# A change to a kernel

A Trainium2 kernel in raw Bass. Each change is traced through the code before it is run; then its result is given, and at the end why.

## The inputs

The reference program's inputs, by name, type and shape:

~~~text
L0_attn_x: float32 [8, 512, 128]
L0_attn_Q_w: float32 [16, 128, 64]
L0_attn_Q_b: float32 [16, 64]
L0_attn_K_w: float32 [16, 128, 64]
L0_attn_K_b: float32 [16, 64]
L0_attn_V_w: float32 [16, 128, 64]
L0_attn_V_b: float32 [16, 64]
L0_attn_O_w: float32 [16, 64, 128]
L0_attn_O_b: float32 [128]
L0_ffn_Wg: float32 [4, 128, 4]
L0_ffn_bg: float32 [4, 4]
L0_ffn_W1: float32 [4, 128, 512]
L0_ffn_b1: float32 [4, 512]
L0_ffn_W2: float32 [4, 512, 128]
L0_ffn_b2: float32 [4, 128]
L0_c: float32 [8, 128]
L0_wmod: float32 [128, 768]
~~~

## The kernel

This version passes the check below. Parts that the changes do not touch are left out, as marked.

~~~python
from contextlib import ExitStack
import concourse.bass as bass
from concourse import mybir
from concourse.alu_op_type import AluOpType as ALU
ACT = mybir.ActivationFunctionType
F32 = mybir.dt.float32
F32R = mybir.dt.float32r
AX_X = mybir.AxisListType.X
P = 128
EPS = 1e-5
NEG = -1.0e30
BIG = 3.0e38
def adaln_block(nc, ins, out):
    x_d, qw_d, qb_d, kw_d, kb_d, vw_d, vb_d, ow_d, ob_d, wg_d, bg_d, w1_d, b1_d, w2_d, b2_d, c_d, wmod_d = ins
    B, S, D = x_d.shape
    H, _, DH = qw_d.shape
    R, _, E = wg_d.shape
    F = w1_d.shape[2]
    TILES = S // P
    PAIRS = H // 2
    FC = F // P
    SCALE = float(DH) ** -0.5
    assert D == P and DH == 64 and S == 512 and TILES == 4 and H == 16 and E == 4
    P_OFF = [P * (i * (i + 1) // 2) for i in range(TILES + 1)]
    P_COLS = P_OFF[TILES]
    PT_OFF = [0, 512, 896, 1152]
    PT_COLS = 1280
    CHUNKS = [
        ([(i, 0) for i in range(4)], 0),
        ([(i, 1) for i in range(1, 4)], 512),
        ([(2, 2), (3, 2), (3, 3)], 896),
    ]
    ITEMS = [
        [("k", 2, 0), ("v", 3, 0)],
        [("q", 3, 0)],
        [("k", 3, 0)],
        [("q", 4, 0), ("v", 4, 0)],
        [("k", 4, 0)],
        [("q", 5, 0), ("v", 5, 0)],
        [("k", 5, 0)],
        [("q", 6, 0), ("v", 6, 0)],
        [("k", 6, 0), ("v", 7, 0)],
        [("q", 7, 0), ("h2", 0, -1)],
        [("k", 7, 0), ("h", 0, 1)],
        [("q", 0, 1)],
        [("k", 0, 1), ("v", 0, 1)],
        [("q", 1, 1), ("v", 1, 1)],
        [("k", 1, 1)],
        [("q", 2, 1), ("v", 2, 1)],
    ]
    ORDER = {
        "pe": (
            [("scores", 0), ("turn", 0), ("turn", 1), ("items", 0), ("scores", 1), ("values", 0), ("turn", 2), ("items", 1),
             ("project", 0)],
            [("scores", 0), ("turn", 0), ("turn", 1), ("items", 0), ("scores", 1), ("values", 0), ("turn", 2), ("items", 1)],
        ),
        "act": (
            [("turn", 0), ("scores", 0), ("items", 0), ("scores", 1), ("items", 1)],
            [("turn", 0), ("scores", 0), ("items", 0), ("scores", 1), ("items", 1), ("values", 0)],
        ),
        "dve": (
            [("scores", 0), ("inverse", 0), ("turn", 1), ("items", 0), ("scores", 1), ("turn", 2), ("items", 1)],
            [("scores", 0), ("inverse", 0), ("turn", 1), ("items", 0), ("scores", 1), ("turn", 2), ("items", 1)],
        ),
    }
    TILE_ORDER = ((0, 3), (1, 2))
    AT = {
        "project6": 0, "project7": 2, "gate": 3, "add": 4, "moments2": 4,
        "root2": 7, "normal2": 7, "moments1": 6, "root1": 7, "normal1": 8,
    }
    FLAT = [(step, item) for step in range(H) for item in ITEMS[step]]
    assert len(FLAT) % 2 == 0
    H_STEP = next(step for step, item in FLAT if item[0] == "h")
    def there(b):
        return not isinstance(b, int) or 0 <= b < B
    with ExitStack() as whole:
        def sb(ctx, name, shape, dt=F32):
            return ctx.enter_context(nc.sbuf_tensor(name, shape, dt))
        def sem(name):
            return whole.enter_context(nc.semaphore(name))
        x_sb = sb(whole, "x_sb", [P, B * TILES * D])
        cur_all = sb(whole, "cur_all", [P, B * S])
        w1_raw = sb(whole, "w1_raw", [P, E * F])
        w2_raw = sb(whole, "w2_raw", [P, E * FC * D])
        ident = sb(whole, "ident", [P, P])
        modT = sb(whole, "modT", [P, 6, B])
        biasT = sb(whole, "biasT", [P, 48])
        wg_sb = sb(whole, "wg_sb", [P, R * E])
        bg_sb = sb(whole, "bg_sb", [P, R, TILES, E])
        NB1 = E * FC
        QB, KB, B1, B2, OB = 0, PAIRS, 2 * PAIRS, 2 * PAIRS + NB1, 2 * PAIRS + NB1 + E
        VB = OB + 1
        NROWS = VB + PAIRS
        earlier = sb(whole, "earlier", [P, E, E])
        ps = [whole.enter_context(nc.psum_tensor(f"bank{i}", [P, 512], F32)) for i in range(8)]
# ... lines 96 to 103 left out
        w_names = ["wq", "wk", "wv", "wo"]
        w_hi = {"wo": sb(whole, "wo_hi", [P, H * DH], F32R)}
        w_lo = {"wo": sb(whole, "wo_lo", [P, H * DH], F32R)}
        norm2 = sb(whole, "norm2", [P, TILES * D])
        gated = sb(whole, "gated", [P, S])
        att = [sb(whole, f"att{i}", [P, S]) for i in range(2)]
        att_hi = [sb(whole, f"att_hi{i}", [P, S], F32R) for i in range(2)]
        att_lo = [sb(whole, f"att_lo{i}", [P, S], F32R) for i in range(2)]
        bn2 = sb(whole, "bn2", [P, TILES, 6])
        mv2 = sb(whole, "mv2", [P, TILES, 2])
        ve2 = sb(whole, "ve2", [P, TILES])
        rstd2 = sb(whole, "rstd2", [P, TILES])
        minus_half = sb(whole, "minus_half", [P, TILES])
        with ExitStack() as ctx:
            for n in ("wq", "wk", "wv"):
                w_hi[n] = sb(ctx, n + "_hi", [P, H * DH], F32R)
                w_lo[n] = sb(ctx, n + "_lo", [P, H * DH], F32R)
            v_sb = [sb(ctx, f"v_sb{i}", [P, TILES, H // 2 * DH]) for i in range(2)]
            prob = sb(ctx, "prob", [P, 4, P_COLS])
            neg_s = [sb(ctx, f"neg_s{n}", [P, 2, (n + 1) * 256]) for n in range(2)]
            pt = [sb(ctx, f"pt{i}", [P, PT_COLS]) for i in range(4)]
            q_hi = [sb(ctx, f"q_hi{i}", [P, S], F32R) for i in range(2)]
            q_lo = [sb(ctx, f"q_lo{i}", [P, S], F32R) for i in range(2)]
            k_hi = [sb(ctx, f"k_hi{i}", [P, S], F32R) for i in range(2)]
            k_lo = [sb(ctx, f"k_lo{i}", [P, S], F32R) for i in range(2)]
            h_f = gated
            h_hi = sb(ctx, "h_hi", [P, S], F32R)
            h_lo = sb(ctx, "h_lo", [P, S], F32R)
            norm1 = sb(ctx, "norm1", [P, TILES * D])
            mask = sb(ctx, "mask", [P, S])
            negmax = sb(ctx, "negmax", [P, 2, TILES])
            sums = sb(ctx, "sums", [P, 4, TILES])
            rinv = sb(ctx, "rinv", [P, 4, TILES])
            bn1 = sb(ctx, "bn1", [P, TILES, 6])
            mv1 = sb(ctx, "mv1", [P, TILES, 2])
            ve1 = sb(ctx, "ve1", [P, TILES])
            rstd1 = sb(ctx, "rstd1", [P, TILES])
            raw = {n: prob[:, i, 0:H * DH] for i, n in enumerate(w_names)}
            wmod_raw = cur_all[:, 0:6 * D]
            c_sb = cur_all[0:B, 1024:1024 + D]
            c_act = cur_all[0:B, 1152:1152 + D]
            c_tanh = cur_all[0:B, 1280:1280 + D]
            siluT = cur_all[:, 1408:1408 + B]
            rows = cur_all[0:NROWS, 1536:1536 + P]
            ga_pos = cur_all[:, 1792:1792 + 2 * B]
            ga_neg = cur_all[:, 1856:1856 + 2 * B]
        su_const = sem("su_const")
        su_tanh = sem("su_tanh")
        su_dve = sem("su_dve")
        su_pe = sem("su_pe")
        f_const = sem("f_const")
# ... lines 155 to 157 left out
        pe_item = {n: sem("pe_" + n) for n in ("q", "k", "v", "h", "h2")}
        pe_s = sem("pe_s")
# ... lines 160 to 163 left out
        act_item = {n: sem("act_" + n) for n in ("q", "k", "v", "h")}
# ... lines 165 to 167 left out
        dve_item = {n: sem("dve_" + n) for n in ("q", "k", "v", "h", "h2")}
# ... lines 169 to 182 left out
        pool_alo = sem("pool_alo")
        pool_rstd1 = sem("pool_rstd1")
        pool_rstd2 = sem("pool_rstd2")
        def after(eng, s, n):
            if not isinstance(n, int) or n > 0:
                eng.wait_ge(s, n)
        def nth(kind, index, b):
            per_row = {"q": PAIRS, "k": PAIRS, "v": 2 * TILES, "h": 1, "h2": 1}[kind]
            return b * per_row + index + 1
        def bank_of(n):
            return ps[n % 2]
        def bank_free(eng, n, b):
            back = n - 2
            while True:
                step, (kind, index, rel) = FLAT[back % len(FLAT)]
                row = b + rel + (back // len(FLAT))
                if there(row):
                    break
                back -= 2
                if back < -2 * len(FLAT):
                    return
            after(eng, act_item["v"] if kind == "v" else dve_item[kind], nth(kind, index, row))
        first = {}
        for n, (step, item) in enumerate(FLAT):
            first.setdefault(step, n)
        def items(b, u):
            return [(first[u] + i, kind, index, b + rel)
                    for i, (kind, index, rel) in enumerate(ITEMS[u]) if there(b + rel)]
        def scored(b, u):
            pair = u // 2 + 1 + u % 2
            return (b, pair) if pair < PAIRS else (b + 1, pair - PAIRS)
        def scored_before(b, u):
            return scored(b, u - 1) if u else scored(b - 1, H - 1)
        def tile_count(b, pair, i, h):
            half = 0 if i in TILE_ORDER[1] else 1
            return ((b * PAIRS + pair) * 2 + half) * 4 + TILE_ORDER[1 - half].index(i) * 2 + h
        def half_count(b, pair, u):
            return (b * PAIRS + pair) * 2 + 1 - u % 2
        def weighted(b, u):
            return (b, u // 2 - 1) if u >= 2 else (b - 1, PAIRS - 1)
        ROWS = 2
        UNITS = ROWS * E
        PAIRED = B // ROWS
        ACT_SPLITS, POOL_SPLITS = (0, 1), (2, 3)
# ... lines 227 to 276 left out
        cw_dram = nc.dram_tensor("expert_weights", (ROWS, E, S), F32, kind="Internal").ap()
# ... lines 278 to 280 left out
        GATE = 11
        LAST = UNITS - 1
        def loops(eng, body):
            body(0, 0, 0, True, False)
            with eng.Fori(0, PAIRED - 1) as pb:
                with eng.Fori(1, R - 1) as r:
                    body(pb, r, pb * R + r, False, False)
                body(pb, R - 1, pb * R + R - 1, False, True)
                body(pb + 1, 0, pb * R + R, True, False)
            with eng.Fori(1, R - 1) as r:
                body(PAIRED - 1, r, r + (PAIRED - 1) * R, False, False)
            body(PAIRED - 1, R - 1, PAIRED * R - 1, False, True)
        block = whole.enter_context(nc.Block())
        @block.sync
        def _(sp):
# ... lines 296 to 299 left out
            def load_weights(n, d):
                sp.dma_start(raw[n].rearrange("p (h d) -> p h d", d=DH), d.rearrange("h m d -> m h d")).then_inc(ld_w[n], 16)
            load_weights("wq", qw_d)
            load_weights("wk", kw_d)
            sp.dma_start(rows[QB:QB + PAIRS, :], qb_d.rearrange("(n two) d -> n (two d)", two=2)).then_inc(ld_bias, 16)
            sp.dma_start(rows[KB:KB + PAIRS, :], kb_d.rearrange("(n two) d -> n (two d)", two=2)).then_inc(ld_bias, 16)
            sp.dma_start(rows[B1:B1 + NB1, :], b1_d.rearrange("e (c f) -> (e c) f", f=P)).then_inc(ld_bias, 16)
            sp.dma_start(rows[B2:B2 + E, :], b2_d).then_inc(ld_bias, 16)
# ... lines 308 to 320 left out
            def spread(k, q):
                sp.wait_ge(act_cwT, q * ROWS + k + 1)
                sp.dma_start(cw_dram[k], cwT[k][:, :]).then_inc(cw_out, 16)
                sp.wait_ge(cw_out, (q * ROWS + k) * 16 + 16)
                for e in range(E):
                    sp.dma_start(cwb[k][:, e, :], cw_dram[k, e].partition_broadcast(P)).then_inc(cw_in[k][e], 16)
            def store(k, pb):
                row = pb * ROWS + k
                sp.wait_ge(dve_res, row + 1)
                sp.dma_start(out_v[bass.ds(row, 1)].rearrange("b p t d -> p (b t) d"),
                             x_sb[:, bass.ds(row * S, S)].rearrange("p (t d) -> p t d", d=D)).then_inc(stored, 16)
            def body(pb, r, q, first, last):
                spread(0, q)
                if first and there(pb - 1):
                    store(1, pb - 1)
                spread(1, q)
                if last:
                    store(0, pb)
# ... lines 339 to 342 left out
        def _(pe):
            def three(out_ap, lhs_hi, lhs_lo, rhs_hi, rhs_lo, start=True, stop=True):
                nc.tensor.matmul(out_ap, lhs_hi, rhs_hi, start=start, stop=False)
                nc.tensor.matmul(out_ap, lhs_hi, rhs_lo, start=False, stop=False)
                return nc.tensor.matmul(out_ap, lhs_lo, rhs_hi, start=False, stop=stop)
            pe.wait_ge(su_const, 4)
            pe.wait_ge(su_dve, 1)
            nc.tensor.transpose(ps[2][:, 128:128 + B], c_act, ident[0:B, 0:B]).then_inc(su_pe, 1)
            pe.wait_ge(su_dve, 2)
            pe.wait_ge(ld_wmod, 16)
            for j in range(6):
                last = nc.tensor.matmul(ps[3][:, j * B:(j + 1) * B], wmod_raw[:, j * D:(j + 1) * D], siluT, start=True, stop=True)
            last.then_inc(su_pe, 1)
            def item(b, n, kind, index, row):
                bank_free(pe, n, b)
                bank = bank_of(n)
                if kind in ("q", "k", "v") and index == 0 and isinstance(row, int) and row == 0:
                    pe.wait_ge(pool_wlo if kind == "v" else dve_wlo, 2 if kind == "k" else 1)
                if kind in ("q", "k"):
                    if kind == "q" and index == 0:
                        pe.wait_ge(pool_hlo, row + 1)
                    w = slice(index * P, (index + 1) * P)
                    name = "w" + kind
                    three(bank[:, :], w_hi[name][:, w], w_lo[name][:, w], h_hi[:, :], h_lo[:, :]).then_inc(pe_item[kind], 1)
                if kind == "v":
                    half, t = divmod(index, TILES)
                    tok, cols = slice(t * P, (t + 1) * P), slice(half * 512, (half + 1) * 512)
                    three(bank[:, :], h_hi[:, tok], h_lo[:, tok], w_hi["wv"][:, cols], w_lo["wv"][:, cols]).then_inc(pe_item[kind], 1)
                if kind in ("h", "h2"):
                    turn_normal(kind, row, bank)
            def scores(b, pair, i):
                if i == TILE_ORDER[1][0]:
                    after(pe, dve_item["q"], nth("q", pair, b))
                    after(pe, dve_item["k"], nth("k", pair, b))
                after(pe, dve_min, tile_count(b, pair, i, 0))
                tok, keys = slice(i * P, (i + 1) * P), slice(0, max(256, (i + 1) * P))
                for n, (q, k) in enumerate(((q_hi, k_hi), (q_hi, k_lo), (q_lo, k_hi))):
                    for h in range(2):
                        half = slice(DH * h, DH * (h + 1))
                        last = nc.tensor.matmul(ps[2 + h][:, keys], q[pair % 2][half, tok], k[pair % 2][half, keys],
                                                start=(n == 0), stop=(n == 2))
                        if n == 2:
                            last.then_inc(pe_s, 1)
            def values(b, pair, part):
                if part == 0:
                    if pair % (PAIRS // 2) == 0:
                        after(pe, act_item["v"], nth("v", TILES * (pair * 2 // PAIRS) + TILES - 1, b))
                    after(pe, act_pt, (b * PAIRS + pair) * 2 + 2)
                    after(pe, act_att, b * PAIRS + pair)
                else:
                    after(pe, dve_pt, (b * PAIRS + pair) * 4 + 4)
                for j in ((0,) if part == 0 else (1, 2, 3)):
                    for h in range(2):
                        head = pair * 2 + h
                        v = slice(head % (H // 2) * DH, (head % (H // 2) + 1) * DH)
                        last = nc.tensor.matmul(ps[6][h * DH:(h + 1) * DH, j * P:S], v_sb[head * 2 // H][:, j, v],
                                                pt[head % 4][:, PT_OFF[j]:PT_OFF[j] + S - j * P],
                                                start=(j == 0), stop=(j == 3))
                if part == 1:
                    last.then_inc(pe_pv, 1)
            def turn(b, u, c):
                if c == 0:
                    after(pe, pool_prob, (b * PAIRS + u // 2) * 2 + 2)
                if c == 2:
                    after(pe, act_pt, b * H + u + 1)
                else:
                    after(pe, dve_pt, (b * H + u) * 2 + c - 1)
                bank = ps[4 + (u * 3 + c) % 2]
                for z, (i, j) in enumerate(CHUNKS[c][0]):
                    col = P_OFF[i] + j * P
                    last = nc.tensor.transpose(bank[:, z * P:(z + 1) * P], prob[:, u % 4, col:col + P], ident[:, :])
                last.then_inc(pe_t, 1)
            def project(b, pair):
                after(pe, pool_alo, b * PAIRS + pair + 1)
                if pair == 0:
                    after(pe, dve_x1, b)
                    if isinstance(b, int) and b == 0:
                        pe.wait_ge(pool_wlo, 2)
                w = slice(pair * D, (pair + 1) * D)
                three(ps[7][:, :], w_hi["wo"][:, w], w_lo["wo"][:, w], att_hi[pair % 2][:, :], att_lo[pair % 2][:, :],
                      start=(pair == 0), stop=(pair == PAIRS - 1)).then_inc(pe_o, 1)
            def turn_gated(row):
                after(pe, dve_y, row + 1)
                for t in range(TILES):
                    tok = slice(t * P, (t + 1) * P)
                    last = nc.tensor.transpose(ps[7][:, tok], gated[:, tok], ident[:, :])
                last.then_inc(pe_yt, 1)
            def turn_normal(kind, row, bank):
                after(pe, dve_norm1 if kind == "h" else dve_norm2, row + 1)
                src = norm1 if kind == "h" else norm2
                for t in range(TILES):
                    tok = slice(t * P, (t + 1) * P)
                    last = nc.tensor.transpose(bank[:, tok], src[:, tok], ident[:, :])
                last.then_inc(pe_item[kind], 1)
            def step(b, u):
                if u == AT["add"] and there(b - 1):
                    turn_gated(b - 1)
                todo = items(b, u)
                for part, i in ORDER["pe"][u % 2]:
                    if part == "scores" and there(scored(b, u)[0]):
                        scores(*scored(b, u), TILE_ORDER[u % 2][i])
                    if part == "turn" and there(b):
                        turn(b, u, i)
                    if part == "values" and there(weighted(b, u)[0]):
                        values(*weighted(b, u), u % 2)
                    if part == "items":
                        for what in (todo[1:] if i else todo[:1]):
                            item(b, *what)
                    if part == "project":
                        if u == AT["project6"] and there(b - 1):
                            project(b - 1, PAIRS - 2)
                        if u == AT["project7"] and there(b - 1):
                            project(b - 1, PAIRS - 1)
                        if u >= 4 and u % 2 == 0 and there(b):
                            project(b, (u - 4) // 2)
            for u in range(6, H_STEP + 1):
                step(-1, u)
            pe.wait_ge(ld_bias, 16 * 6)
            nc.tensor.transpose(ps[2][:, 0:NROWS], rows, ident[0:NROWS, 0:NROWS]).then_inc(su_pe, 1)
            for u in range(H_STEP + 1, H):
                step(-1, u)
# ... lines 464 to 472 left out
            def gate(k, r, q):
                if isinstance(q, int) and q == 0 and k == 0:
                    pe.wait_ge(act_cur, 1)
                else:
                    pe.wait_ge(pool_clo, q * ROWS + k)
                for t in range(TILES):
                    last = nc.tensor.matmul(ps[6][:, t * E:(t + 1) * E], cur[k][:, t * P:(t + 1) * P],
                                            wg_sb[:, bass.ds(r * E, E)], start=True, stop=True)
                last.then_inc(pe_gate, 1)
            def hidden(n, q):
                k, e = divmod(n, E)
                if isinstance(q, int) and q == 0 and k == 0:
                    pe.wait_ge(dve_clo, 1)
                    if e in ACT_SPLITS:
                        pe.wait_ge(ffn_dve_wlo, ACT_SPLITS.index(e) + 1)
                    else:
                        pe.wait_ge(ffn_pool_wlo, 2 * POOL_SPLITS.index(e) + 1)
                for c in range(FC):
                    after(pe, dve_lo, q * (UNITS * FC) + (n - 1) * FC + c + 1)
                    w = slice(c * P, (c + 1) * P)
                    nc.tensor.matmul(ps[c][:, :], w1_hi[:, e, w], cur_hi[k][:, :], start=True, stop=False)
                    nc.tensor.matmul(ps[c][:, :], w1_hi[:, e, w], cur_lo[k][:, :], start=False, stop=False)
                    nc.tensor.matmul(ps[c][:, :], w1_lo[:, e, w], cur_hi[k][:, :], start=False, stop=True).then_inc(pe_hid, 1)
                    if e == 1 and c == 1:
                        turn_weights(n, q)
            def turn_weights(n, q):
                k = n // E
                pe.wait_ge(dve_gate, (q * ROWS + k) * GATE + GATE)
                for t in range(TILES):
                    last = nc.tensor.transpose(ps[6][0:E, t * P:(t + 1) * P], cw2[:, t, :], ident[:, :])
                last.then_inc(pe_cwT, 1)
            def expert(n, q):
                e = n % E
                after(pe, dve_share, q * UNITS + n - 1)
                if isinstance(q, int) and q == 0 and n < E:
                    if e in ACT_SPLITS:
                        pe.wait_ge(ffn_dve_wlo, len(ACT_SPLITS) + ACT_SPLITS.index(e) + 1)
                    else:
                        pe.wait_ge(ffn_pool_wlo, 2 * POOL_SPLITS.index(e) + 2)
                y = ps[4 + n % 2]
                for c in range(FC):
# ... lines 514 to 518 left out
            def finish(k, pb):
                pe.wait_ge(dve_fin, pb * ROWS + k + 1)
                after(pe, dve_res, pb * ROWS + k)
                for t in range(TILES):
                    tok = slice(t * P, (t + 1) * P)
                    last = nc.tensor.transpose(ps[7][:, tok], fin[k][:, tok], ident[:, :])
                last.then_inc(pe_fin, 1)
            def body(pb, r, q, first, last):
                opening = first and not there(pb - 1)
                final = last and isinstance(pb, int)
                for n in range(UNITS):
# ... lines 530 to 545 left out
                    if n:
                        expert(n - 1, q)
                    elif not opening:
                        expert(LAST, q - 1)
                    if opening and n == 4:
                        turn_normal("h2", B - 1, ps[7])
            pe.wait_ge(ld_ffn, 16 * (3 + TILES))
            loops(pe, body)
            expert(LAST, PAIRED * R - 1)
            finish(1, PAIRED - 1)
        @block.scalar
        def _(act):
            act.dma_start(wmod_raw, wmod_d).then_inc(ld_wmod, 16)
            act.wait_ge(ld_c, 16)
            nc.scalar.activation(c_tanh, c_sb, ACT.Tanh, scale=0.5).then_inc(su_tanh, 1)
            def split(name):
                act.wait_ge(ld_w[name], 16)
                nc.scalar.copy(w_hi[name][:, :], raw[name]).then_inc(su_whi, 1)
            split("wq")
            split("wk")
            def item(b, n, kind, index, row):
                bank = bank_of(n)
                if kind in ("q", "k"):
                    act.wait_ge(pe_item[kind], nth(kind, index, row))
                    hi, col = (q_hi, QB) if kind == "q" else (k_hi, KB)
                    nc.scalar.activation(hi[index % 2][:, :], bank[:, :], ACT.Identity,
                                         bias=biasT[:, col + index:col + index + 1]).then_inc(act_item[kind], 1)
                if kind == "v":
                    half, t = divmod(index, TILES)
                    act.wait_ge(pe_item["v"], nth("v", index, row))
                    nc.scalar.copy(v_sb[half][:, t, :], bank[:, :]).then_inc(act_item["v"], 1)
                if kind == "h":
                    act.wait_ge(dve_item["h"], row + 1)
                    nc.scalar.copy(h_hi[:, :], h_f[:, :]).then_inc(act_item["h"], 1)
            def exps(b, pair, i):
                w = slice(P_OFF[i], P_OFF[i + 1])
                first, n = i in TILE_ORDER[1], int(i >= 2)
                for h in range(2):
                    head = 2 * pair + h
                    after(act, dve_min, tile_count(b, pair, i, h) + 1)
                    if first and h == 1:
                        row, late = (b, pair - 2) if pair >= 2 else (b - 1, pair + PAIRS - 2)
                        if there(row):
                            after(act, pe_t, (row * H + 2 * late + 1) * 3 + n + 2)
                    if isinstance(b, int) and b == 0 and pair < 2 and i == TILE_ORDER[1][0]:
                        act.wait_ge(dve_wlo if pair == 0 else pool_wlo, h + 1)
                    nc.scalar.activation(prob[:, head % 4, w], neg_s[n][:, h, 0:(i + 1) * P], ACT.Exp, scale=-1.0,
                                         bias=negmax[:, h, i:i + 1], accum_out=sums[:, head % 4, i:i + 1]).then_inc(act_exp, 1)
            def attended(b, pair):
                after(act, pe_pv, b * PAIRS + pair + 1)
                after(act, pool_alo, b * PAIRS + pair - 1)
                nc.scalar.activation(att[pair % 2][:, :], ps[6][:, :], ACT.Identity,
                                     bias=biasT[:, VB + pair:VB + pair + 1]).then_inc(act_att, 1)
            def turned(b, u, c):
                after(act, pe_t, (b * H + u) * 3 + c + 1)
                dst, width = CHUNKS[c][1], len(CHUNKS[c][0]) * P
                nc.scalar.copy(pt[u % 4][:, dst:dst + width],
                               ps[4 + (u * 3 + c) % 2][:, 0:width]).then_inc(act_pt, 1)
            def step(b, u):
                todo = items(b, u)
                for part, i in ORDER["act"][u % 2]:
                    if part == "scores" and there(scored(b, u)[0]):
                        exps(*scored(b, u), TILE_ORDER[u % 2][i])
                    if part == "turn" and there(b):
                        turned(b, u, i)
                    if part == "values" and u % 2 == 1 and there(weighted(b, u)[0]):
                        attended(*weighted(b, u))
                    if part == "items":
                        for what in (todo[1:] if i else todo[:1]):
                            item(b, *what)
# ... lines 616 to 618 left out
            split("wo")
            act.wait_ge(su_dve, 7)
            for u in range(H_STEP + 1, H):
                step(-1, u)
# ... lines 623 to 631 left out
            def gelu(n, q, c):
                act.wait_ge(pe_hid, q * (UNITS * FC) + n * FC + c + 1)
                b1 = B1 + (n % E) * FC + c
                nc.scalar.activation(ps[c][:, :], ps[c][:, :], ACT.Gelu_apprx_tanh,
                                     bias=biasT[:, b1:b1 + 1]).then_inc(act_hid, 1)
            def high(n, q, c):
                act.wait_ge(act_hid, q * (UNITS * FC) + n * FC + c + 1)
                nc.scalar.copy(hid_hi[n % 2][:, c, :], ps[c][:, :]).then_inc(act_hi, 1)
            def gate_tanh(n, q):
                act.wait_ge(dve_gate, (q * ROWS + n // E) * GATE + 10)
                nc.scalar.activation(th[:, :, :], gap[:, :, :], ACT.Tanh).then_inc(act_tanh, 1)
            def copy_weights(n, q):
                act.wait_ge(pe_cwT, q * ROWS + n // E + 1)
                nc.scalar.activation(cwT[n // E][:, :], ps[6][0:E, :], ACT.Identity, scale=0.5).then_inc(act_cwT, 1)
            def load(k, pb):
                if there(pb - 1):
                    act.wait_ge(dve_fin, (pb - 1) * ROWS + k + 1)
                else:
                    act.wait_ge(dve_item["h2"], k + 1)
                nc.scalar.copy(cur[k][:, :], cur_all[:, bass.ds((pb * ROWS + k) * S, S)]).then_inc(act_cur, 1)
            def body(pb, r, q, first, last):
                for n in range(UNITS):
# ... lines 654 to 664 left out
                    high(n, q, 3)
                    if first and n == 2 and there(pb - 1):
                        load(1, pb)
                    if last and n == 6 and not isinstance(pb, int):
                        load(0, pb + 1)
            load(0, 0)
            nc.scalar.copy(cur_hi[0][:, :], cur_all[:, 0:S]).then_inc(act_chi, 1)
            act.wait_ge(ld_ffn, 16 * (3 + TILES))
            for e in ACT_SPLITS:
                nc.scalar.copy(w1_hi[:, e, :], w1_raw[:, e * F:(e + 1) * F]).then_inc(ffn_act_whi, 1)
            for e in ACT_SPLITS:
                w = slice(e * FC * D, (e + 1) * FC * D)
                nc.scalar.copy(w2_hi[:, e, :, :], w2_raw[:, w].rearrange("p (c d) -> p c d", d=D)).then_inc(ffn_act_whi, 1)
            load(1, 0)
            loops(act, body)
        @block.vector
        def _(dve):
            dve.wait_ge(su_tanh, 1)
            nc.vector.scalar_tensor_tensor(out=c_act, in0=c_tanh, scalar=1.0, in1=c_sb, op0=ALU.add, op1=ALU.mult).then_inc(su_dve, 1)
            def item(b, n, kind, index, row):
                bank = bank_of(n)
                if kind in ("q", "k"):
                    hi, lo, col = (q_hi, q_lo, QB) if kind == "q" else (k_hi, k_lo, KB)
                    dve.wait_ge(act_item[kind], nth(kind, index, row))
                    nc.vector.scalar_tensor_tensor(out=lo[index % 2][:, :], in0=bank[:, :], scalar=biasT[:, col + index:col + index + 1],
                                                   in1=hi[index % 2][:, :].bitcast(F32), op0=ALU.add, op1=ALU.subtract).then_inc(dve_item[kind], 1)
                if kind == "h":
                    dve.wait_ge(pe_item["h"], row + 1)
                    after(dve, pool_hlo, row)
                    nc.vector.tensor_scalar(h_f[:, :], bank[:, :], modT[:, 1, bass.ds(row, 1)], modT[:, 0, bass.ds(row, 1)],
                                            ALU.mult, ALU.add).then_inc(dve_item["h"], 1)
                if kind == "h2":
                    modulate2(row, bank)
            def minima(b, pair, i):
                w = (i + 1) * P
                for h in range(2):
                    after(dve, act_exp, tile_count(b, pair, i, h) - 3)
                    after(dve, pe_s, tile_count(b, pair, i, h) + 1)
                    dve.sem_inc(dve_waited, 1)
                    nc.vector.tensor_tensor_reduce(neg_s[int(i >= 2)][:, h, 0:w], ps[2 + h][:, 0:w], mask[:, S - w:S],
                                                   -SCALE, BIG, ALU.add, ALU.min, negmax[:, h, i:i + 1]).then_inc(dve_min, 1)
            def turned(b, u, c):
                after(dve, pe_t, (b * H + u) * 3 + c + 1)
                dve.sem_inc(dve_waited, 1)
                dst, width = CHUNKS[c][1], len(CHUNKS[c][0]) * P
                nc.vector.tensor_copy(pt[u % 4][:, dst:dst + width],
                                      ps[4 + (u * 3 + c) % 2][:, 0:width]).then_inc(dve_pt, 1)
            def inverse(b, pair, u):
                heads = slice(2 * pair % 4, 2 * pair % 4 + 2)
                tiles = slice(1, 3) if u % 2 else slice(0, 4, 3)
                after(dve, act_exp, half_count(b, pair, u) * 4 + 4)
                nc.vector.reciprocal(rinv[:, heads, tiles], sums[:, heads, tiles]).then_inc(dve_rinv, 1)
            def moments(row, stats, mv, ve, s_bn, s_ve):
                dve.sem_inc(dve_waited, 1)
                for t in range(TILES):
                    last = nc.vector.bn_stats(stats[:, t, :], x_sb[:, bass.ds(row * S + t * D, D)])
                last.then_inc(s_bn, 1)
                after(dve, s_bn, row * 2 + 1)
                dve.sem_inc(dve_waited, 1)
                for t in range(TILES):
                    last = nc.vector.bn_aggr(mv[:, t, :], stats[:, t, :])
                last.then_inc(s_bn, 1)
                after(dve, s_bn, row * 2 + 2)
                nc.vector.tensor_scalar(ve[:, :], mv[:, :, 1], EPS, None, ALU.add).then_inc(s_ve, 1)
            def normalise(row, norm, mv, rstd, s_rstd, s_norm):
                after(dve, s_rstd, row + 1)
                for t in range(TILES):
                    last = nc.vector.tensor_scalar(norm[:, t * D:(t + 1) * D], x_sb[:, bass.ds(row * S + t * D, D)],
                                                   mv[:, t, 0:1], rstd[:, t:t + 1], ALU.subtract, ALU.mult)
                last.then_inc(s_norm, 1)
            def gate_attention(row):
                after(dve, pe_o, (row + 1) * PAIRS)
                nc.vector.tensor_scalar(gated[:, :], ps[7][:, :], biasT[:, OB:OB + 1], modT[:, 2, bass.ds(row, 1)],
                                        ALU.add, ALU.mult).then_inc(dve_y, 1)
            def add_attention(row):
                after(dve, pe_yt, row + 1)
                xr = x_sb[:, bass.ds(row * S, S)]
                nc.vector.tensor_tensor(xr, ps[7][:, :], xr, ALU.add).then_inc(dve_x1, 1)
            def modulate2(row, bank):
                after(dve, pe_item["h2"], row + 1)
                nc.vector.tensor_scalar(cur_all[:, bass.ds(row * S, S)], bank[:, :], modT[:, 4, bass.ds(row, 1)],
                                        modT[:, 3, bass.ds(row, 1)], ALU.mult, ALU.add).then_inc(dve_item["h2"], 1)
            def step(b, u):
                if u == AT["gate"] and there(b - 1):
                    gate_attention(b - 1)
                todo = items(b, u)
                if u == AT["add"] and there(b - 1):
                    add_attention(b - 1)
                for part, i in ORDER["dve"][u % 2]:
                    if part == "scores" and there(scored(b, u)[0]):
                        minima(*scored(b, u), TILE_ORDER[u % 2][i])
                    if part == "turn" and there(b):
                        turned(b, u, i)
                    if part == "items":
                        for what in (todo[1:] if i else todo[:1]):
                            item(b, *what)
                    if part == "inverse" and there(scored_before(b, u)[0]):
                        inverse(*scored_before(b, u), u - 1)
                if u == AT["moments2"] and there(b - 1):
                    after(dve, dve_x1, b)
                    moments(b - 1, bn2, mv2, ve2, dve_bn2, dve_ve2)
                if u == AT["normal2"] and there(b - 1):
                    normalise(b - 1, norm2, mv2, rstd2, pool_rstd2, dve_norm2)
                if u == AT["moments1"] and there(b + 1):
                    moments(b + 1, bn1, mv1, ve1, dve_bn1, dve_ve1)
                if u == AT["normal1"] and there(b + 1):
                    normalise(b + 1, norm1, mv1, rstd1, pool_rstd1, dve_norm1)
            dve.wait_ge(su_pe, 1)
            nc.vector.tensor_scalar(siluT, ps[2][:, 128:128 + B], 0.5, None, ALU.mult).then_inc(su_dve, 1)
            dve.wait_ge(ld_x[0], 16)
            for u in range(6, AT["normal1"] + 1):
                step(-1, u)
            dve.wait_ge(su_pe, 2)
            nc.vector.tensor_copy(modT[:, :, :], ps[3][:, 0:6 * B].rearrange("p (j b) -> p j b", b=B)).then_inc(su_dve, 1)
            dve.wait_ge(su_dve, 3)
            g = modT[:, 2:6:3, :]
            ga_pos_v = ga_pos.rearrange("p (j b) -> p j b", b=B)
            ga_neg_v = ga_neg.rearrange("p (j b) -> p j b", b=B)
            nc.vector.tensor_scalar(ga_pos_v, g, 0.0, 2.0, ALU.is_ge, ALU.mult)
            nc.vector.tensor_scalar(ga_neg_v, g, -1.0, None, ALU.mult)
            nc.vector.tensor_scalar(modT[:, 1:5:3, :], modT[:, 1:5:3, :], 1.0, None, ALU.add).then_inc(su_dve, 1)
            dve.wait_ge(su_dve, 4)
            nc.vector.tensor_scalar(ga_pos_v, ga_pos_v, 1.0, None, ALU.subtract)
            nc.vector.tensor_tensor(ga_neg_v, ga_neg_v, g, ALU.max).then_inc(su_dve, 1)
            dve.wait_ge(su_dve, 5)
            nc.vector.scalar_tensor_tensor(out=g, in0=ga_neg_v, scalar=0.25, in1=ga_pos_v, op0=ALU.max, op1=ALU.mult).then_inc(su_dve, 1)
            dve.wait_ge(su_dve, 6)
            for u in range(AT["normal1"] + 1, H_STEP + 1):
                step(-1, u)
            for n, name in enumerate(("wq", "wk")):
                dve.wait_ge(su_whi, n + 1)
                nc.vector.tensor_tensor(w_lo[name][:, :], raw[name], w_hi[name][:, :].bitcast(F32), ALU.subtract).then_inc(dve_wlo, 1)
            dve.wait_ge(su_pe, 3)
            nc.vector.tensor_copy(biasT[:, 0:NROWS], ps[2][:, 0:NROWS]).then_inc(su_dve, 1)
            dve.wait_ge(su_const, 5)
            for u in range(H_STEP + 1, H):
                step(-1, u)
            dve.wait_ge(ld_x[1], 16)
            for u in range(H):
                step(0, u)
            with dve.Fori(1, B - 1) as b:
                for u in range(H):
                    step(b, u)
            for u in range(H):
                step(B - 1, u)
            step(B, 0)
            step(B, 1)
            def gates(k, r, q):
                base = (q * ROWS + k) * GATE
                by_j = logit[:, :, :].unsqueeze(2).to_broadcast([P, TILES, E, E])
                by_e = logit[:, :, :].unsqueeze(3).to_broadcast([P, TILES, E, E])
                dve.wait_ge(pe_gate, q * ROWS + k + 1)
                nc.vector.tensor_tensor(logit[:, :, :], ps[6][:, 0:TILES * E].rearrange("p (t e) -> p t e", e=E),
                                        bg_sb[:, bass.ds(r, 1), :, :].rearrange("p r t e -> p (r t) e"), ALU.add).then_inc(dve_gate, 1)
                dve.wait_ge(dve_gate, base + 1)
                nc.vector.tensor_tensor(gt[:, :, :, :], by_j, by_e, ALU.is_gt).then_inc(dve_gate, 1)
                nc.vector.tensor_tensor(eq[:, :, :, :], by_j, by_e, ALU.is_equal).then_inc(dve_gate, 1)
# ... lines 822 to 824 left out
                dve.wait_ge(dve_gate, base + 4)
                nc.vector.tensor_tensor(gt[:, :, :, :], gt[:, :, :, :], eq[:, :, :, :], ALU.add).then_inc(dve_gate, 1)
                dve.wait_ge(dve_gate, base + 5)
                nc.vector.tensor_reduce(rank[:, :, :], gt[:, :, :, :], AX_X, ALU.add).then_inc(dve_gate, 1)
                dve.wait_ge(dve_gate, base + 6)
                nc.vector.tensor_scalar(chosen[:, :, :], rank[:, :, :], 2.0, None, ALU.is_lt).then_inc(dve_gate, 1)
                dve.wait_ge(dve_gate, base + 7)
                nc.vector.tensor_tensor(picked[:, :, :], logit[:, :, :], chosen[:, :, :], ALU.mult).then_inc(dve_gate, 1)
                dve.wait_ge(dve_gate, base + 8)
                nc.vector.tensor_reduce(pair_sum[:, :], picked[:, :, :], AX_X, ALU.add).then_inc(dve_gate, 1)
                dve.wait_ge(dve_gate, base + 9)
                nc.vector.scalar_tensor_tensor(out=gap[:, :, :], in0=pair_sum[:, :].unsqueeze(2).to_broadcast([P, TILES, E]),
                                               scalar=-0.5, in1=logit[:, :, :], op0=ALU.mult, op1=ALU.add).then_inc(dve_gate, 1)
            def weights(n, q):
                dve.wait_ge(act_tanh, q * ROWS + n // E + 1)
                nc.vector.scalar_tensor_tensor(out=cw2[:, :, :], in0=th[:, :, :], scalar=1.0, in1=chosen[:, :, :],
                                               op0=ALU.add, op1=ALU.mult).then_inc(dve_gate, 1)
            def low(n, q, c):
                dve.wait_ge(act_hi, q * (UNITS * FC) + n * FC + c + 1)
                nc.vector.tensor_tensor(hid_lo[n % 2][:, c, :], ps[c][:, :], hid_hi[n % 2][:, c, :].bitcast(F32),
                                        ALU.subtract).then_inc(dve_lo, 1)
            def shares(n, q):
                e = n % E
                dve.wait_ge(pe_y, q * UNITS + n + 1)
                dve.wait_ge(cw_in[n // E][e], q * 16 + 16)
                after(dve, pool_cur, q * UNITS + n - 1)
                nc.vector.scalar_tensor_tensor(out=share[n % 2][:, :], in0=ps[4 + n % 2][:, :], scalar=biasT[:, B2 + e:B2 + e + 1],
                                               in1=cwb[n // E][:, e, :], op0=ALU.add, op1=ALU.mult).then_inc(dve_share, 1)
            def finish(k, pb):
                dve.wait_ge(pool_cur, (pb * R + R - 1) * UNITS + (k + 1) * E)
                nc.vector.tensor_scalar(fin[k][:, :], cur[k][:, :], modT[:, 5, bass.ds(pb * ROWS + k, 1)], None,
                                        ALU.mult).then_inc(dve_fin, 1)
            def result(k, pb):
                dve.wait_ge(pe_fin, pb * ROWS + k + 1)
                xr = x_sb[:, bass.ds((pb * ROWS + k) * S, S)]
                nc.vector.tensor_tensor(xr, ps[7][:, :], xr, ALU.add).then_inc(dve_res, 1)
            def body(pb, r, q, first, last):
                opening = first and not there(pb - 1)
# ... lines 863 to 900 left out
            dve.wait_ge(act_chi, 1)
            nc.vector.tensor_tensor(cur_lo[0][:, :], cur_all[:, 0:S], cur_hi[0][:, :].bitcast(F32), ALU.subtract).then_inc(dve_clo, 1)
            for i, e in enumerate(ACT_SPLITS):
                dve.wait_ge(ffn_act_whi, i + 1)
                nc.vector.tensor_tensor(w1_lo[:, e, :], w1_raw[:, e * F:(e + 1) * F], w1_hi[:, e, :].bitcast(F32),
                                        ALU.subtract).then_inc(ffn_dve_wlo, 1)
            def split_second_weights():
                for i, e in enumerate(ACT_SPLITS):
                    dve.wait_ge(ffn_act_whi, len(ACT_SPLITS) + i + 1)
                    w = slice(e * FC * D, (e + 1) * FC * D)
                    nc.vector.tensor_tensor(w2_lo[:, e, :, :], w2_raw[:, w].rearrange("p (c d) -> p c d", d=D),
                                            w2_hi[:, e, :, :].bitcast(F32), ALU.subtract).then_inc(ffn_dve_wlo, 1)
            dve.wait_ge(ld_ffn, 16 * (3 + TILES))
            dve.wait_ge(f_const, 2)
# ... lines 915 to 920 left out
        def _(pool):
# ... lines 922 to 934 left out
            def root2(row):
                after(pool, dve_ve2, row + 1)
                nc.gpsimd.tensor_tensor(rstd2[:, :], ve2[:, :], minus_half[:, :], ALU.pow).then_inc(pool_rstd2, 1)
            def normalise(b, pair, u):
                after(pool, dve_rinv, half_count(b, pair, u) + 1)
                pool.sem_inc(pool_waited, 1)
                for h in range(2):
                    head = (2 * pair + h) % 4
                    for i in TILE_ORDER[u % 2]:
                        w = slice(P_OFF[i], P_OFF[i + 1])
                        last = nc.gpsimd.tensor_scalar(prob[:, head, w], prob[:, head, w], rinv[:, head, i:i + 1], 1.0,
                                                       ALU.mult, ALU.mult)
                last.then_inc(pool_prob, 1)
            def split(b, pair):
                after(pool, act_att, b * PAIRS + pair + 1)
                pool.sem_inc(pool_waited, 1)
                nc.gpsimd.tensor_scalar(att_hi[pair % 2][:, :], att[pair % 2][:, :], 1.0, 1.0, ALU.mult, ALU.mult).then_inc(pool_ahi, 1)
                after(pool, pool_ahi, b * PAIRS + pair + 1)
                nc.gpsimd.tensor_tensor(att_lo[pair % 2][:, :], att[pair % 2][:, :], att_hi[pair % 2][:, :].bitcast(F32),
                                        ALU.subtract).then_inc(pool_alo, 1)
            def step(b, u):
                row, pair = (b, u // 2 - 2) if u >= 4 else (b - 1, u // 2 - 2 + PAIRS)
                if u % 2 == 0 and there(row):
                    split(row, pair)
                if u == AT["root2"] and there(b - 1):
                    root2(b - 1)
                if u == AT["root1"] and there(b + 1):
                    after(pool, dve_ve1, b + 2)
                    nc.gpsimd.tensor_tensor(rstd1[:, :], ve1[:, :], minus_half[:, :], ALU.pow).then_inc(pool_rstd1, 1)
                row, pair = scored_before(b, u)
                if there(row):
                    normalise(row, pair, u - 1)
                if u == H_STEP and there(b + 1):
                    pool.wait_ge(act_item["h"], b + 2)
                    nc.gpsimd.tensor_tensor(h_lo[:, :], h_f[:, :], h_hi[:, :].bitcast(F32), ALU.subtract).then_inc(pool_hlo, 1)
            for u in range(6, H_STEP + 1):
                step(-1, u)
            for n, name in enumerate(("wv", "wo")):
                pool.wait_ge(su_whi, n + 3)
                nc.gpsimd.tensor_tensor(w_lo[name][:, :], raw[name], w_hi[name][:, :].bitcast(F32), ALU.subtract).then_inc(pool_wlo, 1)
            for u in range(H_STEP + 1, H):
                step(-1, u)
# ... lines 977 to 986 left out
            def split(k, q):
                pool.sem_inc(pool_waited, 1)
                nc.gpsimd.tensor_scalar(cur_hi[k][:, :], cur[k][:, :], 1.0, 1.0, ALU.mult, ALU.mult).then_inc(pool_chi, 1)
                pool.wait_ge(pool_chi, q * ROWS + k)
                nc.gpsimd.tensor_tensor(cur_lo[k][:, :], cur[k][:, :], cur_hi[k][:, :].bitcast(F32), ALU.subtract).then_inc(pool_clo, 1)
            def add(n, q):
                k = n // E
                pool.wait_ge(dve_share, q * UNITS + n + 1)
                after(pool, pool_cur, q * UNITS + n)
                nc.gpsimd.tensor_tensor(cur[k][:, :], cur[k][:, :], share[n % 2][:, :], ALU.add).then_inc(pool_cur, 1)
            def split_added(k, q):
                pool.wait_ge(pool_cur, q * UNITS + (k + 1) * E)
                split(k, q + 1)
            def split_new(k, pb):
                pool.wait_ge(act_cur, pb * ROWS + k + 1)
                split(k, pb * R)
            def body(pb, r, q, first, last):
                for n in range(UNITS):
# ... lines 1005 to 1016 left out
                    if n == 3 and first and not there(pb - 1):
                        root2(B - 1)
            def split_weights(raw, hi, lo, count):
                nc.gpsimd.tensor_scalar(hi, raw, 1.0, 1.0, ALU.mult, ALU.mult).then_inc(ffn_pool_whi, 1)
                pool.wait_ge(ffn_pool_whi, count)
                nc.gpsimd.tensor_tensor(lo, raw, hi.bitcast(F32), ALU.subtract).then_inc(ffn_pool_wlo, 1)
            split_new(1, 0)
            pool.wait_ge(ld_ffn, 16 * (3 + TILES))
# ... lines 1025 to 1032 left out
_INS = ["L0_attn_x", "L0_attn_Q_w", "L0_attn_Q_b", "L0_attn_K_w", "L0_attn_K_b", "L0_attn_V_w", "L0_attn_V_b", "L0_attn_O_w",
        "L0_attn_O_b", "L0_ffn_Wg", "L0_ffn_bg", "L0_ffn_W1", "L0_ffn_b1", "L0_ffn_W2", "L0_ffn_b2", "L0_c", "L0_wmod"]
def kernel(**inputs):
# ... lines 1036 to 1040 left out
    for name in _INS:
        a = np.ascontiguousarray(inputs[name])
        arrays["in_" + name] = a
        args.append(nc.dram_tensor("in_" + name, a.shape, mybir.dt.from_np(a.dtype), kind="ExternalInput").ap())
    out = nc.dram_tensor("out_x", inputs["L0_attn_x"].shape, F32, kind="ExternalOutput").ap()
# ... lines 1046 to 1049 left out
~~~

## The check

Each version is built for the chip and then run in the instruction-level simulator with its race detector on. The run must end, and the outputs must be finite and agree with the reference within bounds. A version can fail by a data race, a semaphore race, a deadlock, NaN or inf, wrong values, a read of memory that it has not written, or a refusal by the build. The simulator fills memory that was never written with NaN and refuses most reads of bytes that still belong to an earlier tile.

## Change 1, to the kernel above

~~~diff
--- before.py
+++ after.py
@@ -63,6 +63,7 @@
             [("scores", 0), ("inverse", 0), ("turn", 1), ("items", 0), ("scores", 1), ("turn", 2), ("items", 1)],
         ),
     }
+    ACT_ITEMS = ("q", "v")
     TILE_ORDER = ((0, 3), (1, 2))
     AT = {
         "project6": 0, "project7": 2, "gate": 3, "add": 4, "moments2": 4,
@@ -122,10 +123,8 @@
             prob = sb(ctx, "prob", [P, 4, P_COLS])
             neg_s = [sb(ctx, f"neg_s{n}", [P, 2, (n + 1) * 256]) for n in range(2)]
             pt = [sb(ctx, f"pt{i}", [P, PT_COLS]) for i in range(4)]
-            q_hi = [sb(ctx, f"q_hi{i}", [P, S], F32R) for i in range(2)]
-            q_lo = [sb(ctx, f"q_lo{i}", [P, S], F32R) for i in range(2)]
-            k_hi = [sb(ctx, f"k_hi{i}", [P, S], F32R) for i in range(2)]
-            k_lo = [sb(ctx, f"k_lo{i}", [P, S], F32R) for i in range(2)]
+            q_sb = [sb(ctx, f"q_sb{i}", [P, S]) for i in range(2)]
+            k_sb = [sb(ctx, f"k_sb{i}", [P, S]) for i in range(2)]
             h_f = gated
             h_hi = sb(ctx, "h_hi", [P, S], F32R)
             h_lo = sb(ctx, "h_lo", [P, S], F32R)
@@ -201,7 +200,7 @@
                 back -= 2
                 if back < -2 * len(FLAT):
                     return
-            after(eng, act_item["v"] if kind == "v" else dve_item[kind], nth(kind, index, row))
+            after(eng, act_item[kind] if kind in ACT_ITEMS else dve_item[kind], nth(kind, index, row))
         first = {}
         for n, (step, item) in enumerate(FLAT):
             first.setdefault(step, n)
@@ -372,17 +371,14 @@
                     turn_normal(kind, row, bank)
             def scores(b, pair, i):
                 if i == TILE_ORDER[1][0]:
-                    after(pe, dve_item["q"], nth("q", pair, b))
-                    after(pe, dve_item["k"], nth("k", pair, b))
+                    for kind in ("q", "k"):
+                        after(pe, act_item[kind] if kind in ACT_ITEMS else dve_item[kind], nth(kind, pair, b))
                 after(pe, dve_min, tile_count(b, pair, i, 0))
-                tok, keys = slice(i * P, (i + 1) * P), slice(0, max(256, (i + 1) * P))
-                for n, (q, k) in enumerate(((q_hi, k_hi), (q_hi, k_lo), (q_lo, k_hi))):
-                    for h in range(2):
-                        half = slice(DH * h, DH * (h + 1))
-                        last = nc.tensor.matmul(ps[2 + h][:, keys], q[pair % 2][half, tok], k[pair % 2][half, keys],
-                                                start=(n == 0), stop=(n == 2))
-                        if n == 2:
-                            last.then_inc(pe_s, 1)
+                tok, keys = slice(i * P, (i + 1) * P), slice(0, (i + 1) * P)
+                for h in range(2):
+                    half = slice(DH * h, DH * (h + 1))
+                    nc.tensor.matmul(ps[2 + h][:, keys], q_sb[pair % 2][half, tok], k_sb[pair % 2][half, keys],
+                                     start=True, stop=True).then_inc(pe_s, 1)
             def values(b, pair, part):
                 if part == 0:
                     if pair % (PAIRS // 2) == 0:
@@ -565,10 +561,10 @@
             split("wk")
             def item(b, n, kind, index, row):
                 bank = bank_of(n)
-                if kind in ("q", "k"):
+                if kind in ("q", "k") and kind in ACT_ITEMS:
                     act.wait_ge(pe_item[kind], nth(kind, index, row))
-                    hi, col = (q_hi, QB) if kind == "q" else (k_hi, KB)
-                    nc.scalar.activation(hi[index % 2][:, :], bank[:, :], ACT.Identity,
+                    dst, col = (q_sb, QB) if kind == "q" else (k_sb, KB)
+                    nc.scalar.activation(dst[index % 2][:, :], bank[:, :], ACT.Identity,
                                          bias=biasT[:, col + index:col + index + 1]).then_inc(act_item[kind], 1)
                 if kind == "v":
                     half, t = divmod(index, TILES)
@@ -683,11 +679,11 @@
             nc.vector.scalar_tensor_tensor(out=c_act, in0=c_tanh, scalar=1.0, in1=c_sb, op0=ALU.add, op1=ALU.mult).then_inc(su_dve, 1)
             def item(b, n, kind, index, row):
                 bank = bank_of(n)
-                if kind in ("q", "k"):
-                    hi, lo, col = (q_hi, q_lo, QB) if kind == "q" else (k_hi, k_lo, KB)
-                    dve.wait_ge(act_item[kind], nth(kind, index, row))
-                    nc.vector.scalar_tensor_tensor(out=lo[index % 2][:, :], in0=bank[:, :], scalar=biasT[:, col + index:col + index + 1],
-                                                   in1=hi[index % 2][:, :].bitcast(F32), op0=ALU.add, op1=ALU.subtract).then_inc(dve_item[kind], 1)
+                if kind in ("q", "k") and kind not in ACT_ITEMS:
+                    dve.wait_ge(pe_item[kind], nth(kind, index, row))
+                    dst, col = (q_sb, QB) if kind == "q" else (k_sb, KB)
+                    nc.vector.tensor_scalar(dst[index % 2][:, :], bank[:, :], biasT[:, col + index:col + index + 1], None,
+                                            ALU.add).then_inc(dve_item[kind], 1)
                 if kind == "h":
                     dve.wait_ge(pe_item["h"], row + 1)
                     after(dve, pool_hlo, row)
@@ -797,6 +793,7 @@
             dve.wait_ge(su_pe, 3)
             nc.vector.tensor_copy(biasT[:, 0:NROWS], ps[2][:, 0:NROWS]).then_inc(su_dve, 1)
             dve.wait_ge(su_const, 5)
+            dve.wait_ge(su_dve, 7)
             for u in range(H_STEP + 1, H):
                 step(-1, u)
             dve.wait_ge(ld_x[1], 16)
~~~

### Trace

1. The hunks in order.
   - `ACT_ITEMS = ("q", "v")` is a new constant.
   - Eight F32R buffers (`q_hi/lo`, `k_hi/lo`) become four F32 buffers `q_sb`, `k_sb`, each [128, 512].
   - `bank_free` picks `act_item` for q and v, `dve_item` for k, h and h2. It touches ps[0] and ps[1].
   - PE `scores`: the same choice of semaphores, one fp32 matmul per head in place of three, keys `0:(i+1)*P`, banks ps[2] and ps[3], semaphore `pe_s`.
   - Of q and k, ACT `item` handles only q and writes `q_sb`.
   - Of q and k, DVE `item` handles only k, waits on `pe_item["k"]` and writes `k_sb`.
   - DVE setup gains `dve.wait_ge(su_dve, 7)`.

2. Who increments what now? `act_item["q"]` and `act_item["v"]` come from ACT, `dve_item["k"]`, `["h"]` and `["h2"]` from DVE. `dve_item["q"]` and `act_item["k"]` are never incremented. Among the printed waiters: `bank_free` (v, q to ACT, the rest to DVE), `scores` (q to ACT, k to DVE), `load` on `dve_item["h2"]`, and Pool on `act_item["h"]`. None of these names a dead semaphore. Values: `nth("q", pair, b)` is b*8+pair+1, one increment per item, as before.

3. Can PE overwrite ps[0] or ps[1] while a reader is still busy? FLAT holds 26 items, so parity is stable across rows. A q bank now has one reader, the ACT activation, which increments `act_item["q"]`. A k bank has one reader, DVE `tensor_scalar`, which increments `dve_item["k"]`. Item n waits for n-2. At step 1, q3 is n=2; n-2=0 is k2, so it waits for `dve_item["k"]` = b*8+3. k3 (n=3) waits for v3 through ACT. q4 (n=4) waits for q3 through `act_item["q"]`. In row -1 the first real items find nothing earlier and return. For q and k, each filled bank now has one reader, ACT or DVE. No collision.

4. Is `q_sb` or `k_sb` rewritten while scores still read it? Pair p scores at steps 2p-3 (tiles 1, 2) and 2p-2 (tiles 0, 3), modulo 16.
   - First: k2 at step 0 overwrites `k_sb[0]`, holding pair 0, scored at steps 13 and 14 of the row before.
   - q3 at step 1 overwrites slot 1; pair 1 was scored at steps 15 and 0.
   - Middle: q5 at step 5; pair 3 was scored at 3 and 4. q7 at step 9; pair 5 was scored at 7 and 8.
   - Last: q0 of the next row at step 11 and k0 at step 12; pair 6 was scored at 9 and 10. q1 and k1 at 13 and 14; pair 7 at 11 and 12. q2 at 15; pair 0 at 13 and 14.

   In each case the item's matmul follows those scores on PE, and the writer waits on its `pe_item`. The Trainium skill's TensorE page states that MATMULs start and complete in program order, so that wait covers the older reads.

5. Do scores read finished data? Tile 1 opens each pair and `TILE_ORDER[1][0]` is 1, so both waits precede the first matmul of the pair. Pair 0 of row 0: q0 at step(-1, 11), k0 at step(-1, 12), scores at step(-1, 13). The later tiles follow on PE. Each slot is written in full, 512 columns.

6. The new matmul: lhsT is [64, 128] F32, rhs [64, (i+1)*128] F32, output at most 512 fp32 columns, one bank. Both operands start at partition 0 or 64 together. The two row tiles write different banks, ps[2] and ps[3]. Fp32 operands already appear in `values` and `gate`. With `start=True, stop=True` the bank's bits are cleared and data overwritten, so nothing stale is added. For i=0 the width falls from 256 to 128; does anybody read columns 128 to 255? `minima` takes `w = (i+1)*P` = 128 and `exps` reads `0:(i+1)*P`. Nobody does.

7. `pe_s`: two increments per tile, h=0 then h=1, the same total as before. `minima` for h waits for `tile_count + 1`; for (0, 0, tile 1) that is 1 and 2. PE waits `dve_min >= tile_count(.., 0)` before refilling either bank, so both older reads are finished.

8. Operand legality: `nc.vector.tensor_scalar(dst, bank, biasT[...], None, ALU.add)` has one PSUM tensor, a [P, 1] fp32 pointer and an SBUF fp32 output, which is legal. Identity into F32 SBUF from PSUM is too. Numerically, q+bias in full fp32 replaces a split into high and low parts, and loses no term.

9. biasT on DVE: it is written by DVE's own `tensor_copy(biasT...)`, the seventh `su_dve` increment (c_act, siluT, modT, the three after it up to the `scalar_tensor_tensor` on g, then this one). That makes 1 to 7. This same-engine read-after-write, with no drain between, needs a semaphore: by the Trainium skill's VectorE page the DRAIN after each op does not make it safe. Previously the `act_item` wait brought it; now `dve.wait_ge(su_dve, 7)` sits before steps 11 to 15, and the first k is in step 12. The increment precedes the wait in the queue and depends only on `su_pe` 3, which PE raises after its own step 10. It cannot block itself.

10. Waits lost: DVE no longer waits on `act_item["q"]` and `["k"]`. Which DVE writes leaned on that?
   - `gate_attention` rewrites `gated`, which is `h_f`, read by ACT's copy and Pool's subtraction. It waits for `pe_o`; PE had waited `pool_hlo >= row + 1` at q0, and Pool had waited `act_item["h"]`. Covered.
   - `neg_s` and `negmax`: `act_exp >= tile_count - 3` covers index tile_count-4, the former use of that slot and head, and tile_count-8 for negmax.
   - `rinv`: the next inverse on those heads waits `act_exp`. ACT had by then waited `pe_t` for the pair two back, and PE's turn waited `pool_prob`. Covered.
   - `pt`: DVE waits `pe_t` at step u, and values of the old head ended on PE by step u-1.

   ACT loses k's `pe_item` wait. Does the write of prob at h=0 need it? At step 1, `turned(b, 1, 0)` comes first and waits `pe_t` = 3*1+1, past all transposes of head 0. Covered.

11. Does the smaller attention region put FFN buffers over something still live? The layout moves by 8 KiB less use. ACT's last `attended` waits for `pe_pv` = B*8, behind every attention read by PE of q, k, h, pt and prob. PE in turn waited on the DVE and Pool writers, and the last `exps` waited on `dve_min`, so mask reads are done. ACT's `load(0, 0)` follows; DVE waits `act_chi`, and Pool's `split_new` waits `act_cur`. A shifted overlay stays ordered in the printed lines. Some of the hand-over and `body` is left out, and not guessed at.

12. Cycles: PE order is unchanged. ACT's q waits only on PE; DVE's k waits only on PE and sits in the same queue place as the old low part. The dependency graph loses the ACT-to-DVE edge for both kinds and gains no backward edge. Its bank releases come no later than before.

13. Weighing: no fault was found. The riskiest new access is DVE's read of `biasT` for k0, closed by `dve.wait_ge(su_dve, 7)`; next is the rewriting of `k_sb`, closed by `dve.wait_ge(pe_item[kind], ...)` and PE order. What remains is the chance of a dead semaphore or an overlay in a left-out line. The forecast is that the version passes.

Verdict before the run: it passes the check (chance of passing: 88 in 100).

### Result

The version passed the check.

## Why change 1 passed

A near version failed with a data race:

~~~text
RaceCondition: Single-core race (core 0)
READ(biasT) without proper synchronization with prior op WRITE(biasT) which is DVE instruction #26, but this READ is only synchronized with DVE instructions through #25.
Prior Instruction I-6870 : DVE TensorCopy wait:S[su_pe]>=3 out=[dt.float32@biasT_set:[[48, 128], [1, 45]]] in=[dt.float32@bank2_set:[[512, 128], [1, 45]]]  update:S[su_dve]++1
[cut]
~~~

From that version to this one:

~~~diff
--- before.py
+++ after.py
@@ -50,7 +50,17 @@
     ]
     ORDER = {
-        "pe": ([("scores", 0), ("turn", 0), ("turn", 1), ("items", 0), ("scores", 1), ("values", 0), ("turn", 2), ("items", 1), ("project", 0)], [("scores", 0), ("turn", 0), ("turn", 1), ("items", 0), ("scores", 1), ("values", 0), ("turn", 2), ("items", 1)]),
-        "act": ([("turn", 0), ("scores", 0), ("items", 0), ("scores", 1), ("items", 1)], [("turn", 0), ("scores", 0), ("items", 0), ("scores", 1), ("items", 1), ("values", 0)]),
-        "dve": ([("scores", 0), ("inverse", 0), ("turn", 1), ("items", 0), ("scores", 1), ("turn", 2), ("items", 1)], [("scores", 0), ("inverse", 0), ("turn", 1), ("items", 0), ("scores", 1), ("turn", 2), ("items", 1)]),
+        "pe": (
+            [("scores", 0), ("turn", 0), ("turn", 1), ("items", 0), ("scores", 1), ("values", 0), ("turn", 2), ("items", 1),
+             ("project", 0)],
+            [("scores", 0), ("turn", 0), ("turn", 1), ("items", 0), ("scores", 1), ("values", 0), ("turn", 2), ("items", 1)],
+        ),
+        "act": (
+            [("turn", 0), ("scores", 0), ("items", 0), ("scores", 1), ("items", 1)],
+            [("turn", 0), ("scores", 0), ("items", 0), ("scores", 1), ("items", 1), ("values", 0)],
+        ),
+        "dve": (
+            [("scores", 0), ("inverse", 0), ("turn", 1), ("items", 0), ("scores", 1), ("turn", 2), ("items", 1)],
+            [("scores", 0), ("inverse", 0), ("turn", 1), ("items", 0), ("scores", 1), ("turn", 2), ("items", 1)],
+        ),
     }
     ACT_ITEMS = ("q", "v")
@@ -784,4 +794,5 @@
             nc.vector.tensor_copy(biasT[:, 0:NROWS], ps[2][:, 0:NROWS]).then_inc(su_dve, 1)
             dve.wait_ge(su_const, 5)
+            dve.wait_ge(su_dve, 7)
             for u in range(H_STEP + 1, H):
                 step(-1, u)
~~~

The weakest place is DVE's new read of `biasT` as the pointer scalar when it writes `k_sb`. DVE itself fills that tensor with `nc.vector.tensor_copy(biasT[:, 0:NROWS], ...)`, the seventh `su_dve` increment. Before the change, DVE's q and k work waited on `act_item[kind]`. ACT had passed `act.wait_ge(su_dve, 7)` before producing them, so the wait arrived through ACT. Now DVE waits only on `pe_item["k"]`, which does not carry the completion of that copy.

`dve.wait_ge(su_dve, 7)`, placed before the steps from `H_STEP + 1`, supplies it directly. The near version differs from this one by the layout of `ORDER` and by that single line. Its message names the write, DVE instruction #26, `TensorCopy` into `biasT`, and says the read is synchronized only through #25. The reading instruction is cut; it is likely the first k `tensor_scalar`.

The deciding rule is in the message: queue order on DVE does not count as completion. The Trainium skill's VectorE page agrees, stating that the DRAIN after each op does not make a same-engine read-after-write safe. Whether the near version would read stale values on a chip, with other work between, is not run.

The rest holds because q and k each have one bank reader, whose semaphore `bank_free` now selects through `ACT_ITEMS`, and `pe_s` still rises once per head and tile.

The trace in hindsight. The forecast was right. Step 9 decided it: it counted `su_dve` to 7, saw that the `act_item` wait had carried `biasT` before, and named the added wait as the closing line. The near version's message confirms that this line is needed. No step's conclusion is false, though the list of printed waiters in step 2 leaves out ACT's wait on `dve_item["h"]`, which DVE still increments, and PE's wait on `act_item["v"]` in `values`, which ACT still increments. Recounted: 26 items, k2 giving b*8+3, pair p scored at 2p-3 and 2p-2, buffers shrinking by 8 KiB. Step 11 rested partly on left-out hand-over and `body` lines, and said so. The pass settles, for the simulator only, the overlay doubt of step 11 and the dead-semaphore doubt of step 13.

To carry over. When a change drops a cross-engine wait, check whether that wait also carried the completion of the engine's own earlier write, here `biasT`, and find the direct semaphore wait that replaces it.
